# A change to a kernel

A Trainium2 kernel in raw Bass. Each change is traced through the code before it is run; then its result is given, and at the end why.

## The inputs

The reference program's inputs, by name, type and shape:

~~~text
x: float32 [32, 32, 256]
ctx_512: float32 [32, 257, 128]
L0_xattn_Wq: float32 [256, 256]
L0_xattn_bq: float32 [256]
L0_xattn_Wk: float32 [128, 256]
L0_xattn_bk: float32 [256]
L0_xattn_Wv: float32 [128, 256]
L0_xattn_bv: float32 [256]
L0_xattn_Wo: float32 [256, 256]
L0_xattn_bo: float32 [256]
L0_attn_gain: float32 []
L0_attn_w_q: float32 [256, 256]
L0_attn_w_k: float32 [256, 256]
L0_attn_w_v: float32 [256, 256]
L0_attn_w_o: float32 [256, 256]
L0_ffn_gate_w: float32 [8, 256]
L0_ffn_beta: float32 [8]
L0_ffn_gate_proj_w: float32 [8, 256, 512]
L0_ffn_up_proj_w: float32 [8, 256, 512]
L0_ffn_down_proj_w: float32 [8, 512, 256]
L0_ffn_shared_gate_w: float32 [1, 256, 512]
L0_ffn_shared_up_w: float32 [1, 256, 512]
L0_ffn_shared_down_w: float32 [1, 512, 256]
~~~

## The kernel

This version passes the check below. Parts that the changes do not touch are left out, as marked.

~~~python
import concourse.bass as bass
from concourse import mybir
from contextlib import ExitStack
F32 = mybir.dt.float32
F32R = mybir.dt.float32r
F16 = mybir.dt.float16
I32 = mybir.dt.int32
U32 = mybir.dt.uint32
ALU = mybir.AluOpType
ACT = mybir.ActivationFunctionType
AX = mybir.AxisListType
B, S, E = 32, 32, 256
LK, C = 257, 128
H, D = 16, 16
NE, M = 8, 512
P = 128
TOK = B * S
NT = TOK // P
SPT = P // S
G = 4
UW = 65
VP = 66
WW = 264
WD = WW + 16
TILES = (2 * TOK + NE * (P - 1)) // P
LN_EPS = 1e-5
# ... lines 27 to 33 stand in the diff
RW = E + 8
NR = 7
NV = 6
W4T = 3
def perceiver_kernel(nc, a, out, xs_dram, u_dram):
    ctx = ExitStack()
    with ctx:
        def sb(name, shape, dt=F32, stack=ctx):
            return stack.enter_context(nc.sbuf_tensor(name, shape, dt))
# ... lines 43 to 45 left out
        bank = [quad[:, i, :] for i in range(4)] + [ctx.enter_context(nc.psum_tensor(f"bank{i}", [P, 512], F32)) for i in range(4, 8)]
        ident = sb("ident", [P, P])
        ident16 = sb("ident16", [P, P], F16)
        head_mask = sb("head_mask", [P, 8, 16])
        tri = sb("tri", [P, P])
        far_f = [sb(f"far_f{i}", [P, P]) for i in range(2)]
        far = [sb(f"far{i}", [P, P], F16) for i in range(2)]
        ones = sb("ones", [P, P])
# ... lines 54 to 56 left out
        shift_c = sb("shift_c", [P, 1])
        pad_row = sb("pad_row", [P, RW])
        acc = sb("acc", [P, NT, E])
# ... lines 60 to 63 left out
        wk = sb("wk", [P, E])
        wv = sb("wv", [P, E])
        wo = sb("wo", [P, 2, E])
        bqkv = sb("bqkv", [P, 3, 2])
# ... lines 68 to 74 stand in the diff
        xnT = sb("xnT", [P, 2, TOK], F32, st)
        x = sb("x", [P, NT, E], F32, st)
# ... lines 77 to 88 stand in the diff
        prob = [sb(f"prob{i}", [P, G, LK], F32, sa) for i in range(4)]
        cTs = sb("cT", [P, 8 * LK], F32, sa)
        cT = [cTs[:, 4 * LK * i:4 * LK * (i + 1)].rearrange("p (b n) -> p b n", b=4) for i in range(2)]
        oT = cTs[:, 0:2 * TOK].rearrange("p (h n) -> p h n", h=2)
        qm = [sb(f"qm{i}", [P, 2, 4, S, 4], F32, sa) for i in range(2)]
        kT = [sb(f"kT{i}", [P, 2, LK], F32, sa) for i in range(3)]
        v_hi = [sb(f"v_hi{i}", [P, 2, G, VP], F16, sa) for i in range(NV)]
        v_lo = [sb(f"v_lo{i}", [P, 2, G, VP], F16, sa) for i in range(NV)]
        negmax = [sb(f"negmax{i}", [P, G], F32, sa) for i in range(4)]
        p16 = [sb(f"p16{i}", [P, 2, 2, 2, 256], F16, sa) for i in range(2)]
        pT = [sb(f"pT{i}", [P, 2, 8, P], F16, sa) for i in range(3)]
        un = [sb(f"un{i}", [P, WW], F32, sa) for i in range(4)]
        wide = [sb(f"wide{i}", [P, 4 * WD], F32, sa) for i in range(2)]
        den = [sb(f"den{i}", [P, G, 4], F32, sa) for i in range(2)]
        cat = [sb(f"cat{i}", [P, E], F32, sa) for i in range(2)]
        ccT = [sb(f"ccT{i}", [P, 2, P], F32, sa) for i in range(2)]
        clT = sb("clT", [P, B], F32, sa)
        clb = sb("clb", [P, B, S], F32, sa)
        bo_f = sb("bo_f", [P, E], F32, sa)
        wss = sb("wss", [P, 4, 2], F32, sa)
        wsc = sb("wsc", [P, 4, 2], F32, sa)
        sa.close()
        sc = ExitStack()
        wdn = sb("wdn", [P, NE, 4, E], F32, sc)
# ... lines 113 to 121 left out
        lg = sb("lg", [P, NT, NE], F32, sc)
        sel = sb("sel", [P, NT, NE], F32, sc)
# ... lines 124 to 126 left out
        oh = sb("oh", [P, 2, NT, NE], F32, sc)
        both = sb("both", [P, NT, NE], F32, sc)
        tmp = sb("tmp", [P, 2, NT, NE], F32, sc)
        gate = sb("gate", [P, 2, NT], F32, sc)
        before = sb("before", [P, NE, NT + 1], F32, sc)
        cz = sb("cz", [P, NE, NT + 1], F32, sc)
        cm = sb("cm", [P, NE, NT + 1], F32, sc)
        slot = sb("slot", [P, NT, NE], F32, sc)
        cmpk = sb("cmpk", [P, NE, 8], F32, sc)
        ntile = sb("ntile", [P, NE], F32, sc)
        tend = sb("tend", [P, NE + 1], F32, sc)
        cmpj = sb("cmpj", [P, 24, NE], F32, sc)
# ... lines 139 to 143 left out
        wgu = sb("wgu", [P, NE, 2, 2, M], F32, sc)
# ... lines 145 to 155 left out
        sr.close()
        def s_(names):
            return [sem(n) for n in names.split()]
        ld_x, ld_w, ld_m, ld_b, ld_s, ld_e, ld_d, xs_pad = s_("ld_x ld_w ld_m ld_b ld_s ld_e ld_d xs_pad")
# ... lines 160 to 166 stand in the diff
        id_ok, mask_ok, id16_ok, cl_ok, v_ones = s_("id_ok mask_ok id16_ok cl_ok v_ones")
        ln1_stat, ln1_dev = s_("ln1_stat ln1_dev")
        w4_sq, w4_rt, w4_n, w4_ps, w4_ok = s_("w4_sq w4_rt w4_n w4_ps w4_ok")
        LNT_ps, lnt_out, Q_ps, qm_ok = s_("LNT_ps lnt_out Q_ps qm_ok")
        K0_ps, K1_ps, k0_out, k1_out, V_ps, v_his, v_los = s_("K0_ps K1_ps k0_out k1_out V_ps v_his v_los")
        S_ps, mx, exps, p_his, p_los, p_last = s_("S_ps mx exps p_his p_los p_last")
        U_ps, u_out = s_("U_ps u_out")
        turned = s_("turned0 turned1 turned2")
        un_out = s_("un_out0 un_out1 un_out2 un_out3")
        wide_in = s_("wide_in0 wide_in1")
# ... lines 177 to 184 stand in the diff
        stored = sem("stored")
        wh_g, wh_u, wl_g, wl_u, xh_ok, yr_out = s_("wh_g wh_u wl_g wl_u xh_ok yr_out")
        N_BIAS = 3
# ... lines 188 to 199 left out
        def pair(p):
            return slice(2 * p * P, (2 * p + 2) * P)
        def qk_bank(t):
            return bank[(0, 1, 2, 0, 5, 6, 6, 7)[t]]
        def vt_bank(p):
# ... lines 205 to 210 stand in the diff
                def context(g):
                    sp.dma_start(cT[g % 2][:, :, :], a["ctxT"][g]).then_inc(ld_c[g % 2], 16)
                sp.dma_start(x[:, 0:1, :], x_rows[:, 0:1, :]).then_inc(ld_x0, 16)
# ... lines 214 to 221 left out
                sp.dma_start(clT[:, :], a["clT"]).then_inc(ld_g, 16)
                sp.dma_start(gwT[:, :, :], a["gwT"]).then_inc(ld_g, 16)
# ... lines 224 to 237 left out
                for n in range(B):
                    t, j = divmod(n, 4)
                    if n + 1 < B:
# ... lines 241 to 251 left out
                sp.dma_start(sgu[:, 0, :, :], a["L0_ffn_shared_gate_w"].rearrange("a (k p) m -> p (a k) m", p=P)).then_inc(ld_s, 16)
                sp.dma_start(sgu[:, 1, :, :], a["L0_ffn_shared_up_w"].rearrange("a (k p) m -> p (a k) m", p=P)).then_inc(ld_s, 16)
                sp.dma_start(sdn[:, :, :], a["L0_ffn_shared_down_w"].rearrange("a (k p) n -> p (a k) n", p=P)).then_inc(ld_s, 16)
                sp.wait_ge(pool_k, 3)
                sp.dma_start(xs_dram.rearrange("(j p) e -> p j e", p=P),
                             pad_row[:, :].rearrange("p (a e) -> p a e", a=1).to_broadcast([P, TILES, RW])).then_inc(xs_pad, 16)
                for e in range(NE):
                    sp.dma_start(wgu[:, e, 0, :, :], a["L0_ffn_gate_proj_w"][e].rearrange("(k p) m -> p k m", p=P)).then_inc(ld_e, 16)
                    sp.dma_start(wgu[:, e, 1, :, :], a["L0_ffn_up_proj_w"][e].rearrange("(k p) m -> p k m", p=P)).then_inc(ld_e, 16)
                sp.wait_ge(W2_ps, NT)
                for e in range(NE):
# ... lines 263 to 265 left out
                for t in range(NT):
                    sp.wait_ge(y_out, t + 1)
                    sp.dma_start(out_rows[:, t, :], acc[:, t, :]).then_inc(stored, 16)
                    if t == NT // 2:
                        sp.wait_ge(scat, 16 * 2 * NT)
# ... lines 271 to 280 left out
            def _(pool):
                links = [0]
                def link(ins):
                    links[0] += 1
                    ins.then_inc(pool_c, 1)
                    pool.wait_ge(pool_c, links[0])
                link(pool.memset(ident[:, :], 0.0))
                pool.affine_select(out=ident[:, :], in_=ident[:, :], compare_op=ALU.not_equal, fill=1.0,
# ... lines 289 to 293 left out
                link(pool.affine_select(out=head_mask[:, :, :], in_=head_mask[:, :, :], compare_op=ALU.is_ge, fill=0.0,
                                        base=15, pattern=[[16, 8], [0, 16]], channel_multiplier=-1))
                pool.tensor_tensor(out=mask4[:, :], in0=head_mask[:, 0:4, 0], in1=head_mask[:, 4:8, 0], op=ALU.add).then_inc(mask_ok, 1)
# ... lines 297 to 305 stand in the diff
                pool.dma_start(bo[:, :], a["L0_xattn_bo"].partition_broadcast(P)).then_inc(ld_b, 16)
                pool.dma_start(beta[:, :], a["L0_ffn_beta"].partition_broadcast(P)).then_inc(ld_b, 16)
                pool.dma_start(gain[:, :], a["L0_attn_gain"].partition_broadcast(P)).then_inc(ld_b, 16)
# ... lines 309 to 312 left out
                def split(n, h):
# ... lines 314 to 317 left out
                    pool.tensor_scalar(out=p16[n % 2][:, h, 0, :, :], in0=prob[n % 4][:, h2, 0:256], scalar1=1.0, scalar2=0.0,
                                       op0=ALU.mult, op1=ALU.add).then_inc(p_his, 1)
                    pool.wait_ge(p_his, 2 * n + h + 1)
                    pool.tensor_tensor(out=p16[n % 2][:, h, 1, :, :], in0=prob[n % 4][:, h2, 0:256], in1=p16[n % 2][:, h, 0, :, :],
                                       op=ALU.subtract).then_inc(p_los, 1)
                def bias(t):
                    pool.wait_ge(ln_rows, t + 1)
                    pool.tensor_tensor(out=x[:, t, :], in0=x[:, t, :], in1=bo_f[:, :], op=ALU.add).then_inc(res_bias, 1)
                def far_factor(i, step):
# ... lines 327 to 329 left out
                    elif step < 5:
                        link(pool.affine_select(out=head, in_=head, compare_op=ALU.not_equal, fill=(1.0, FAR)[i], base=-S * (step - 1),
                                                pattern=[[-1, 8], [0, 16]], channel_multiplier=1))
                    elif step < 9:
                        link(pool.affine_select(out=far_f[i][:, :], in_=far_f[i][:, :], compare_op=ALU.not_equal, fill=(1.0, -FAR)[i],
                                                base=-(S * (step - 5) + 8), pattern=[[0, P]], channel_multiplier=1))
                    else:
                        pool.tensor_copy(far[i][:, :], far_f[i][:, :]).then_inc(far_ok, 1)
                for n in range(B):
# ... lines 339 to 342 left out
                    pool.tensor_copy(un[j][:, 4 * UW:WW], prob[n % 4][:, :, 256:257].rearrange("p g a -> p (g a)")).then_inc(p_last, 1)
                    if n == 3:
                        pool.wait_ge(ld_g, 32)
                        pool.tensor_copy(clb[:, :, :], clT[:, :].rearrange("p (b a) -> p b a", a=1).to_broadcast([P, B, S])).then_inc(cl_ok, 1)
                    if n in (8, 9):
                        pool.wait_ge(w4_rt, 1)
                        for w in (2 * n - 16, 2 * n - 15):
                            for o in range(2):
                                pool.tensor_scalar(out=wraw[:, w, o, :], in0=wraw[:, w, o, :], scalar1=wsc[:, w, o:o + 1], scalar2=1.0,
                                                   op0=ALU.mult, op1=ALU.mult).then_inc(w4_n, 1)
# ... lines 353 to 360 left out
                pool.wait_ge(slot_ok, 1)
                pool.wait_ge(xs_pad, 16)
                pool.wait_ge(info_ok, 1)
                for t in range(NT):
                    for r in range(2):
                        pool.indirect_dma_start(xs_dram, bass.IndirectOffsetOnAxis(ap=sl_i[:, r, t:t + 1], axis=0),
                                                xrows[:, t, :], None).then_inc(scat, 16)
# ... lines 368 to 374 left out
            def _(act):
                def copy(o, i):
                    return act.activation(o, i, ACT.Copy)
# ... lines 378 to 381 left out
                def n2_out_(p):
                    act.wait_ge(N2_ps, p + 1)
                    copy(xnT[:, :, pair(p)], bank[6][:, :].rearrange("p (k n) -> p k n", k=2)).then_inc(n2_out, 1)
                def n3_out_(p):
                    act.wait_ge(N3_ps, p + 1)
                    copy(xnT[:, :, pair(p)], bank[2 + p % 2][:, :].rearrange("p (k n) -> p k n", k=2)).then_inc(n3_out, 1)
                def qk_out_(t):
                    act.wait_ge(QK_ps, t + 1)
                    wait(act, ss_ok, t - 1)
                    act.activation(sq[t % 2][:, :], qk_bank(t)[:, :], ACT.Square).then_inc(sq_ok, 1)
                    copy(qk[:, t, :], qk_bank(t)[:, :]).then_inc(qk_out, 1)
# ... lines 393 to 398 stand in the diff
                    act.activation(rn[:, tiles, :], ss[:, tiles, :], ACT.Sqrt).then_inc(rt_ok, 1)
                def weights_(t):
                    act.wait_ge(SB_ps, t + 1)
                    if t == 0:
                        act.wait_ge(p_los, 2 * B)
                        act.wait_ge(p_last, B)
                    elif t >= 4:
                        act.wait_ge(OB_ps, t - 3)
                    act.activation(prob[t % 4][:, :, 0:256], quad[:, :, 0:256], ACT.Exp, bias=shift_c[:, 0:1]).then_inc(exb, 1)
# ... lines 408 to 414 left out
                def v_hi_(m):
                    act.wait_ge(V_ps, m + 1)
                    wait(act, U_ps, m - NV + 1)
                    copy(v_hi[m % NV][:, :, :, 0:64].rearrange("p t g d -> p (t g) d"), bank[5][:, :].rearrange("p (n d) -> p n d", d=64)).then_inc(v_his, 1)
                def lnt_out_(t):
                    act.wait_ge(LNT_ps, t + 1)
                    copy(xnT[:, :, t * P:(t + 1) * P], bank[4][:, 0:2 * P].rearrange("p (k n) -> p k n", k=2)).then_inc(lnt_out, 1)
                def cc_out_(t):
                    act.wait_ge(CC_ps, t + 1)
                    copy(ccT[t % 2][:, :, :], bank[4][:, 0:2 * P].rearrange("p (k n) -> p k n", k=2)).then_inc(cc_out, 1)
                def exp_(m, h):
# ... lines 426 to 429 left out
                    for g in (2 * h, 2 * h + 1):
                        act.activation(prob[m % 4][:, g, :], quad[:, g, 0:LK], ACT.Exp, bias=negmax[m % 4][:, g:g + 1]).then_inc(exps, 1)
                def u_out_(n):
                    act.wait_ge(U_ps, n + 1)
                    wait(act, un_out[n % 4], 16 * (n // 4))
                    copy(un[n % 4][:, 0:4 * UW], bank[7][:, 0:4 * UW]).then_inc(u_out, 1)
# ... lines 436 to 459 left out
                for n in range(B - 3):
# ... lines 461 to 463 left out
                    if n + 4 < B:
# ... lines 465 to 467 left out
                    if n + 4 < B:
                        k_out(n + 4, 1)
                    exp_(n + 3, 1)
                    if n + 4 < B:
# ... lines 472 to 485 left out
                    if t in (W4T, W4T + 1) and j < 2:
                        i = 2 * (t - W4T) + j
                        act.wait_ge(w4_ps, i + 1)
                        copy(w4T[:, i % 2, 2 * (i // 2):2 * (i // 2) + 2, :], bank[4][:, :].rearrange("p (w o) -> p w o", w=2)).then_inc(w4_ok, 1)
                    if n == B - 5:
# ... lines 491 to 496 left out
                u_out_(B - 3)
                qk_out_(2)
                u_out_(B - 2)
# ... lines 500 to 505 left out
                u_out_(B - 1)
                weights_(0)
                qk_out_(5)
                weights_(1)
# ... lines 510 to 532 stand in the diff
                    wait(act, hid_ok, q - 1)
                    act.activation(sg[s][:, :], bank[2 * s][:, :], ACT.Silu).then_inc(silu_ok, 1)
                def hidden(q):
                    act.wait_ge(HT_ps, q + 1)
                    wait(act, Y_ps, q - 1)
                    copy(hT[q % 2][:, :, :], bank[5][:, :].rearrange("p (k n) -> p k n", k=4)).then_inc(ht_out, 1)
                def high(k):
                    e = act.value_load(te_i[0:1, k:k + 1], min_val=0, max_val=NE - 1)
                    if k > 0:
                        act.wait_ge(GU_ps, NT + k - 1)
                    for n in range(2):
                        copy(wh[k % 2][:, n, :, :], wgu[:, bass.ds(e, 1), n, :, :].rearrange("p a k m -> p (a k) m")).then_inc((wh_g, wh_u)[n], 1)
# ... lines 545 to 552 left out
                for q in range(NT - 1):
                    silu(q + 1)
                    hidden(q)
                    if q == NT - 3:
                        act.wait_ge(te_ok, 1)
                        act.wait_ge(ld_e, 16 * 2 * NE)
                        high(0)
                    if q == 0:
                        act.wait_ge(gl_ok, 1)
                        act.activation(gate[:, :, :], gate[:, :, :], ACT.Exp, scale=-1.0).then_inc(ge_ok, 1)
# ... lines 563 to 572 left out
            def _(dve):
                links = [0]
                def link(ins):
                    links[0] += 1
                    ins.then_inc(dve_c, 1)
                    dve.wait_ge(dve_c, links[0])
                def tt(o, i0, i1, op):
                    return dve.tensor_tensor(out=o, in0=i0, in1=i1, op=op)
# ... lines 581 to 590 left out
                def masked_q(t):
                    dve.wait_ge(Q_ps, t + 1)
                    wait(dve, S_ps, 8 * (t - 1))
                    for f in range(2):
                        dve.scalar_tensor_tensor(out=qm[t % 2][:, f, :, :, :].rearrange("p b q h -> p (b q) h"),
# ... lines 596 to 598 left out
                                                 op0=ALU.add, op1=ALU.mult).then_inc(qm_ok, 1)
# ... lines 600 to 607 left out
                def sums_(t):
                    dve.wait_ge(wide_in[t % 2], 16 * (t // 2 + 1))
                    total, plast = sums(t)
                    link(tt(den[t % 2][:, :, :], total, plast, ALU.add))
                    dve.reciprocal(den[t % 2][:, :, :], den[t % 2][:, :, :]).then_inc(den_ok, 1)
                def last_key(t):
                    dve.wait_ge(VL_ps, t + 1)
                    tt(cat[t % 2][:, :].rearrange("p (g h d) -> p g h d", g=G, h=4), bank[4][:, 0:E].rearrange("p (g h d) -> p g h d", g=G, h=4),
                       sums(t)[1].rearrange("p g (h a) -> p g h a", a=1).to_broadcast([P, G, 4, D]), ALU.mult).then_inc(vl_out, 1)
                def cat_(t):
# ... lines 618 to 620 left out
                    link(tt(c4, c4, diag(t), ALU.add))
                    tt(c4, c4, den[t % 2][:, :, :].rearrange("p g (h a) -> p g h a", a=1).to_broadcast([P, G, 4, D]), ALU.mult).then_inc(cat_ok, 1)
                def x2_(t):
                    dve.wait_ge(WO_ps, t + 1)
                    dve.wait_ge(res_bias, t + 1)
                    tt(x[:, t, :], x[:, t, :], bank[4][:, 0:E], ALU.add).then_inc(x2_ok, 1)
# ... lines 627 to 629 left out
                def first_rows(t):
                    dve.tensor_scalar(out=xn[:, t, :], in0=x[:, t, :], scalar1=ln_mv[:, t, 0:1], scalar2=ln_rs[:, t:t + 1],
                                      op0=ALU.subtract, op1=ALU.mult).then_inc(ln_rows, 1)
# ... lines 633 to 636 left out
                def invert(i, signal, span):
                    tiles = slice(*span)
                    dve.wait_ge(signal, i + 1)
                    link(dve.reciprocal(ln_rs[:, tiles], ln_rs[:, tiles]))
                def norm_rows(t, signal):
                    dve.tensor_scalar(out=xn[:, t, :], in0=x[:, t, :], scalar1=ln_mv[:, t, 0:1], scalar2=ln_rs[:, t:t + 1],
                                      op0=ALU.subtract, op1=ALU.mult).then_inc(signal, 1)
# ... lines 644 to 646 left out
                def scales(g):
# ... lines 648 to 650 left out
                    link(dve.tensor_scalar(out=r, in0=r, scalar1=D ** -0.5, scalar2=MP_EPS, op0=ALU.mult, op1=ALU.add))
                    link(dve.reciprocal(r, r))
                    link(dve.scalar_tensor_tensor(out=rw[:, tiles, :], in0=r[:, :, 0:H], scalar=S ** -0.5, in1=r[:, :, H:2 * H],
                                                  op0=ALU.mult, op1=ALU.mult))
                def qn_(t):
                    dve.wait_ge(qk_out, t + 1)
                    tt(heads(qk[:, t, 0:E]), heads(qk[:, t, 0:E]), rw[:, t, :].rearrange("p (h a) -> p h a", a=1).to_broadcast([P, H, D]),
# ... lines 658 to 667 stand in the diff
                    dve.scalar_tensor_tensor(out=x[:, t, :], in0=xn[:, t, :], scalar=MP_MIX, in1=x[:, t, :], op0=ALU.mult,
                                             op1=ALU.add).then_inc(x3_ok, 1)
                def x3_stats(t):
                    dve.wait_ge(x3_ok, t + 1)
# ... lines 672 to 679 left out
                dve.tensor_copy(ident16[:, :], ident[:, :]).then_inc(id16_ok, 1)
# ... lines 681 to 698 left out
                for n in range(B - 3):
# ... lines 700 to 711 left out
                    if n + 4 < B:
# ... lines 713 to 715 left out
                    if n == 0:
                        dve.wait_ge(BO_ps, 1)
                        dve.wait_ge(ld_b, 16 * N_BIAS)
                        tt(bo_f[:, :], bank[4][:, 0:E], bo[:, :], ALU.add).then_inc(bo_ok, 1)
                    if n == 5:
                        dve.wait_ge(w4_dev, 1)
                        link(dve.tensor_scalar(out=wsc[:, :, :], in0=wsc[:, :, :], scalar1=E ** -0.5, scalar2=MP_EPS, op0=ALU.mult, op1=ALU.add))
                        link(dve.reciprocal(wsc[:, :, :], wsc[:, :, :]))
                        dve.tensor_scalar(out=wsc[:, :, :], in0=wsc[:, :, :], scalar1=gain[:, 0:1], scalar2=E ** -0.5, op0=ALU.mult,
                                          op1=ALU.mult).then_inc(w4_rt, 1)
# ... lines 726 to 761 left out
                o_(0)
                x2_(NT - 1)
                x2_stats(NT - 1)
                dve.wait_ge(x2_st, NT)
                gather(SPANS[2], n2_stat)
                o_(1)
# ... lines 768 to 793 stand in the diff
                invert(0, n3_dev, SPANS[0])
                norm_rows(0, n3_rows)
                norm_rows(1, n3_rows)
                o_(6)
                norm_rows(2, n3_rows)
                norm_rows(3, n3_rows)
                x3_(5)
                x3_stats(5)
                gather(SPANS[1], n3_stat)
                o_(7)
                x3_(6)
# ... lines 805 to 808 left out
                x3_(7)
                x3_stats(7)
                gather(SPANS[2], n3_stat)
                invert(2, n3_dev, SPANS[2])
                norm_rows(6, n3_rows)
# ... lines 814 to 821 stand in the diff
                link(last)
                for t in range(NT):
                    last = dve.max_index(tidx[:, t, :], top[:, t, :], sel[:, t, :])
                link(last)
                link(dve.tensor_copy(tix[:, :, :], tidx[:, :, 0:2].rearrange("p t r -> p r t")))
                for r in range(2):
                    last = tt(oh[:, r, :, :], iota_f[:, 0:NE].rearrange("p (a e) -> p a e", a=1).to_broadcast([P, NT, NE]),
                              tix[:, r, :].rearrange("p (t a) -> p t a", a=1).to_broadcast([P, NT, NE]), ALU.is_equal)
                link(last)
                tt(both[:, :, :], oh[:, 0, :, :], oh[:, 1, :, :], ALU.add).then_inc(both_ok, 1)
                for r in range(2):
                    last = tt(tmp[:, r, :, :], oh[:, r, :, :], lg[:, :, :], ALU.mult)
                link(last)
                dve.tensor_reduce(gate[:, :, :], tmp[:, :, :, :], axis=AX.X, op=ALU.add).then_inc(gl_ok, 1)
                def up(q):
# ... lines 837 to 840 left out
                    tt(hid[s][:, :], sg[s][:, :], bank[2 * s + 1][:, :], ALU.mult).then_inc(hid_ok, 1)
# ... lines 842 to 845 left out
                link(dve.tensor_scalar(out=sel[:, 0, :], in0=iota_f[:, 0:8], scalar1=float(P), scalar2=None, op0=ALU.mult))
                up(0)
                dve.wait_ge(RK_ps, 1)
                link(dve.tensor_copy(cz[:, :, 1:NT + 1], bank[4][:, 64:128].rearrange("p (t e) -> p e t", t=NT)))
                link(dve.tensor_tensor_scan(before[:, :, :].rearrange("p e t -> p (e t)"), cm[:, :, :].rearrange("p e t -> p (e t)"),
                                            cz[:, :, :].rearrange("p e t -> p (e t)"), 0.0, ALU.mult, ALU.add))
                link(tt(cmpk[:, :, :], before[:, :, NT:NT + 1].to_broadcast([P, NE, 8]),
                        sel[:, 0:1, :].to_broadcast([P, NE, 8]), ALU.is_gt))
                link(dve.tensor_reduce(ntile[:, :], cmpk[:, :, :], axis=AX.X, op=ALU.add))
                link(dve.tensor_tensor_scan(tend[:, 1:NE + 1], ones[:, 0:NE], ntile[:, :], 0.0, ALU.mult, ALU.add))
                link(dve.tensor_scalar(out=sel[:, 1, :], in0=tend[:, 0:NE], scalar1=float(P), scalar2=None, op0=ALU.mult))
                link(tt(slot[:, :, :], before[:, :, 0:NT].rearrange("p e t -> p t e"), sel[:, 1:2, :].to_broadcast([P, NT, NE]), ALU.add))
                link(tt(slot[:, :, :], slot[:, :, :], bank[4][:, 128:192].rearrange("p (t e) -> p t e", t=NT), ALU.add))
                for r in range(2):
                    last = tt(tmp[:, r, :, :], oh[:, r, :, :], slot[:, :, :], ALU.mult)
                link(last)
                link(dve.tensor_reduce(sl_f[:, :, :], tmp[:, :, :, :], axis=AX.X, op=ALU.add))
                dve.tensor_copy(sl_i[:, :, :], sl_f[:, :, :]).then_inc(slot_ok, 1)
                up(1)
                dve.wait_ge(ge_ok, 1)
# ... lines 866 to 868 left out
                dve.reciprocal(xrows[:, :, E + 3:E + 5].rearrange("p t r -> p r t"), gate[:, :, :]).then_inc(info_ok, 1)
                link(tt(cmpj[:, :, :], iota_f[:, 0:24].rearrange("p (j a) -> p j a", a=1).to_broadcast([P, 24, NE]),
                        tend[:, 1:NE + 1].rearrange("p (a e) -> p a e", a=1).to_broadcast([P, 24, NE]), ALU.is_ge))
                link(dve.tensor_reduce(te_f[:, :], cmpj[:, :, :], axis=AX.X, op=ALU.add))
                dve.tensor_scalar(out=te_i[:, :], in0=te_f[:, :], scalar1=float(NE - 1), scalar2=None, op0=ALU.min).then_inc(te_ok, 1)
                def xt_(k):
                    dve.wait_ge(XT_ps, k + 1)
                    row = xrow[k % NR]
                    dve.scalar_tensor_tensor(out=ghit[k % 2][:, :], in0=row[:, E + 1:E + 3], scalar=te_f[:, k:k + 1], in1=row[:, E + 3:E + 5],
                                             op0=ALU.is_equal, op1=ALU.mult).then_inc(g_hit, 1)
# ... lines 879 to 885 left out
                def y_(q):
                    s = q % 2
                    dve.wait_ge(Y_ps, q + 1)
                    tt(acc[:, q, :], x[:, q, :], bank[6 + s][:, 0:E], ALU.add).then_inc(y_out, 1)
# ... lines 890 to 896 left out
                for q in range(1, NT - 1):
# ... lines 898 to 901 left out
                    if q == NT - 3:
                        dve.wait_ge(te_ok, 1)
                        dve.wait_ge(scat, 16 * 2 * NT)
# ... lines 905 to 914 left out
            def _(pe):
                def mm(o, l, r, first=True, last=True):
                    return pe.matmul(o, l, r, start=first, stop=last)
                def k_(m, f):
# ... lines 919 to 926 left out
                    mm(bank[6 + f][:, 0:LK], wk[:, f * P:(f + 1) * P], cT[m // 4 % 2][:, m % 4, :]).then_inc((K0_ps, K1_ps)[f], 1)
# ... lines 928 to 932 left out
                def s_(m, h):
                    t, j = divmod(m, 4)
                    pe.wait_ge((k0_out, k1_out)[h], m + 1)
                    if j == 0:
                        pe.wait_ge(qm_ok, 2 * t + h + 1)
                    if m > 0:
                        pe.wait_ge(exps, 4 * (m - 1) + 2 * h + 2)
                    for r in range(2):
                        rows = slice(64 * r, 64 * r + 64)
                        last = mm(quad[:, 2 * h + r, 0:LK], qm[t % 2][rows, h, j, :, :].rearrange("p q h -> p (q h)"), kT[m % 3][rows, h, :])
                    last.then_inc(S_ps, 1)
                def u_(n):
                    pe.wait_ge(turned[n % 3], 32 * (n // 3 + 1))
                    pe.wait_ge(v_los, n + 1)
                    pe.wait_ge(k1_out, min(n + 4, B))
# ... lines 948 to 956 left out
                def lnt_(t):
                    pe.wait_ge(ln_rows, t + 1)
# ... lines 959 to 974 left out
                def vl_(t):
                    pe.wait_ge(cl_ok, 1)
                    mm(bank[4][:, 0:E], clb[:, 4 * t:4 * t + 4, :].rearrange("f b s -> f (b s)"), wv[:, :]).then_inc(VL_ps, 1)
# ... lines 978 to 1034 left out
                def n2_(p):
                    pe.wait_ge(n2_rows, 2 * p + 2)
                    if p == 0:
                        pe.wait_ge(k0_out, B)
# ... lines 1039 to 1041 left out
                def qk_(t):
                    pe.wait_ge(n2_out, t // 2 + 1)
                    if t < 3:
                        pe.wait_ge(exps, 4 * B)
                    elif t == 3:
                        pe.wait_ge(qk_out, 1)
                    elif t == 4:
                        pe.wait_ge(v_los, B)
                    elif t == 7:
                        pe.wait_ge(x3_ok, 1)
                    for k in range(2):
                        last = mm(qk_bank(t)[:, :], xnT[:, k, t * P:(t + 1) * P], w4T[:, k, 0:2, :].rearrange("p w o -> p (w o)"), k == 0, k == 1)
                    last.then_inc(QK_ps, 1)
                def vt_(p):
                    if p == 2:
                        pe.wait_ge(u_out, B)
                    elif p == 3:
                        pe.wait_ge(qk_out, 7)
                    else:
                        pe.wait_ge((exps, vt_out)[p], (4 * B, 1)[p])
                    for h in range(2):
                        for k in range(2):
                            last = mm(vt_bank(p)[:, h * 256:(h + 1) * 256], w4T[:, k, 2, h * P:(h + 1) * P], xnT[:, k, pair(p)], k == 0, k == 1)
                    last.then_inc(VT_ps, 1)
                def sb_(t):
                    pe.wait_ge(qn_ok, t + 1)
                    if t == 0:
                        pe.wait_ge(far_ok, 2)
                        pe.wait_ge(qk_out, 4)
                        pe.wait_ge(vt_out, 2)
                    else:
                        pe.wait_ge(exb, t)
                    for h in range(2):
                        for b in range(4):
                            rows = slice(S * b, S * b + S)
                            mm(quad[:, b, h * P:(h + 1) * P], far[0][rows, :], far[1][rows, :], True, False)
                        for b in range(4):
                            rows = slice(S * b, S * b + S)
                            last = mm(quad[:, b, h * P:(h + 1) * P], qk[rows, t, E + h * P:E + (h + 1) * P], qk[rows, t, h * P:(h + 1) * P], False, True)
                    last.then_inc(SB_ps, 1)
# ... lines 1082 to 1088 stand in the diff
                    else:
                        pe.wait_ge(o_out, t - 1)
# ... lines 1091 to 1099 stand in the diff
                        pe.wait_ge(vt_out, 3)
                    elif t == 1:
                        pe.wait_ge(qk_out, NT)
                    elif t == 2:
                        pe.wait_ge(vt_out, NT // 2)
                    else:
                        pe.wait_ge(x3_ok, t - 1)
                    for k in range(2):
                        last = mm(w2_bank(t)[:, 0:E], oT[:, k, t * P:(t + 1) * P], w4T[:, k, 3, :], k == 0, k == 1)
                    last.then_inc(W2_ps, 1)
                def n3_(p):
                    pe.wait_ge(n3_rows, 2 * p + 2)
                    if p == 0:
                        pe.wait_ge(exb, NT)
# ... lines 1114 to 1128 stand in the diff
                def up_half(q, n):
                    s = q % 2
                    if n == 0:
                        wait(pe, silu_ok, q - 1)
                    else:
                        wait(pe, hid_ok, q - 1)
                    o = bank[2 * s + n][:, :]
                    if q < NT:
                        for k in range(2):
                            last = mm(o, xnT[:, k, q * P:(q + 1) * P], sgu[:, n, k, :], k == 0, k == 1)
                    else:
                        if n == 0:
                            pe.wait_ge(xt_out, q - NT + 1)
                        pe.wait_ge((wl_g, wl_u)[n], q - NT + 1)
                        for k in range(2):
                            mm(o, xh[s][:, k, :], wh[s][:, n, k, :], k == 0, False)
                            mm(o, xh[s][:, k, :], wl[s][:, n, k, :], False, False)
                            last = mm(o, xl[s][:, k, :], wh[s][:, n, k, :], False, k == 1)
                    last.then_inc(G_ps if n == 0 else GU_ps, 1)
                def hidden(q):
                    pe.wait_ge(hid_ok, q + 1)
                    wait(pe, ht_out, q)
                    for k in range(4):
                        last = pe.transpose(bank[5][:, k * P:(k + 1) * P], hid[q % 2][:, k * P:(k + 1) * P], ident[:, :])
                    last.then_inc(HT_ps, 1)
                def down(q):
# ... lines 1155 to 1158 left out
                    for k in range(4):
# ... lines 1160 to 1163 left out
                        last = mm(bank[6 + s][:, 0:E], hT[s][:, k, :], r, k == 0, k == 3)
                    last.then_inc(Y_ps, 1)
                def rows(k):
                    pe.wait_ge(row_in[k % NR], (k // NR + 1) * 16)
                    wait(pe, xt_out, k)
                    for f in range(2):
                        last = pe.transpose(bank[4][:, f * P:(f + 1) * P], xrow[k % NR][:, f * P:(f + 1) * P], ident[:, :])
# ... lines 1171 to 1188 left out
                s_(1, 0)
                s_(1, 1)
# ... lines 1191 to 1196 left out
                s_(2, 0)
                s_(2, 1)
                pe.wait_ge(v_ones, 2 * NV)
                for n in range(B - 3):
                    s_(n + 3, 0)
                    u_(n)
                    if n + 4 < B:
                        k_(n + 4, 0)
                    s_(n + 3, 1)
                    inner(n)
                    if n + 4 < B:
# ... lines 1208 to 1210 left out
                    if n == B - 5:
# ... lines 1212 to 1215 left out
                inner(B - 3)
                qk_(1)
                vt_(0)
                u_(B - 3)
                inner(B - 2)
                qk_(2)
                u_(B - 2)
# ... lines 1223 to 1228 left out
                u_(B - 1)
                sb_(0)
                qk_(5)
                sb_(1)
                vt_(2)
                pe.wait_ge(x2_ok, NT - 1)
                vl_(NT - 1)
# ... lines 1236 to 1252 stand in the diff
                sb_(5)
# ... lines 1254 to 1281 stand in the diff
                for q in range(NT - 1):
                    up_half(q + 1, 0)
                    hidden(q)
                    if q == NT - 2:
                        rows(0)
                    up_half(q + 1, 1)
                    down(q)
                pe.wait_ge(te_ok, 1)
                for k in range(-1, TILES):
                    q = NT + k
                    if k + 1 < TILES:
                        up_half(q + 1, 0)
# ... lines 1294 to 1297 left out
                    if k + 1 < TILES:
                        up_half(q + 1, 1)
                    if k == 0:
                        pe.wait_ge(ld_d, 16 * NE)
                    down(q)
_INS = ['x', 'L0_xattn_Wq', 'L0_xattn_Wk', 'L0_xattn_Wv', 'L0_xattn_Wo', 'L0_xattn_bo', 'L0_attn_gain', 'L0_attn_w_q', 'L0_attn_w_k', 'L0_attn_w_v', 'L0_attn_w_o',
        'L0_ffn_beta', 'L0_ffn_gate_proj_w', 'L0_ffn_up_proj_w', 'L0_ffn_down_proj_w',
        'L0_ffn_shared_gate_w', 'L0_ffn_shared_up_w', 'L0_ffn_shared_down_w']
def kernel(**inputs):
    import numpy as _np
# ... lines 1308 to 1310 left out
    nc = _bacc.Bacc("TRN2", target_bir_lowering=False, num_devices=1)
    arrays, aps = {}, {}
    given = {name: _np.asarray(inputs[name]) for name in _INS}
# ... lines 1314 to 1320 stand in the diff
        if v.ndim == 0:
            v = v.reshape(1)
        arrays[f"in_{name}"] = v
# ... lines 1324 to 1329 left out
    return r.results[0]["out_0"][0:TOK].reshape(B, S, E)
~~~

## The check

Each version is built for the chip and then run in the instruction-level simulator with its race detector on. The run must end, and the outputs must be finite and agree with the reference within bounds. A version can fail by a data race, a semaphore race, a deadlock, NaN or inf, wrong values, a read of memory that it has not written, or a refusal by the build. The simulator fills memory that was never written with NaN and refuses most reads of bytes that still belong to an earlier tile.

## Change 1, to the kernel above

~~~diff
--- before.py
+++ after.py
@@ -27,7 +27,6 @@
 MP_EPS = 1e-4
 MP_MIX = 0.5 / (0.5 ** 2 + 0.5 ** 2) ** 0.5
 ATT_SHIFT = -20.0
-VW = S + 1
 EARLY = 6
 SPANS = ((0, 4), (4, 6), (6, 8))
 FAR = 16384.0
@@ -68,7 +67,7 @@
         mask4 = sb("mask4", [P, 4])
         bo = sb("bo", [P, E])
         gain = sb("gain", [P, 1])
-        gwT = sb("gwT", [P, 2, NE])
+        gwT = sb("gwT", [P, 2, S])
         beta = sb("beta", [P, NE])
         st = ExitStack()
         w4T = sb("w4T", [P, 2, 4, E], F32, st)
@@ -77,12 +76,12 @@
         xrows = sb("xrows", [P, NT, RW], F32, st)
         xn = xrows[:, :, 0:E]
         sa = ExitStack()
-        vT = sb("vT", [P, 2, B, VW], F32, sa)
+        vT = sb("vT", [P, 2, B, S], F32, sa)
         sq = [sb(f"sq{i}", [P, 512], F32, sa) for i in range(2)]
         ss = sb("ss", [P, NT, 32], F32, sa)
         rn = sb("rn", [P, NT, 32], F32, sa)
         rw = sb("rw", [P, NT, H], F32, sa)
-        rden = [sb(f"rden{i}", [P, 8], F32, sa) for i in range(2)]
+        rden = [sb(f"rden{i}", [P, E], F32, sa) for i in range(2)]
         qk = sb("qk", [P, NT, 512], F32, sa)
         wraw = qk[:, 0:4, :].rearrange("p w (o n) -> p w o n", o=2)
         wsq = qk[:, 4:8, :].rearrange("p w (o n) -> p w o n", o=2)
@@ -160,7 +159,7 @@
         ld_x0, ld_q, ld_k, ld_v, ld_g = s_("ld_x0 ld_q ld_k ld_v ld_g")
         ld_c = s_("ld_c0 ld_c1")
         pool_k, pool_c, dve_c, act_c = s_("pool_k pool_c dve_c act_c")
-        ln_rows, vt_ones = s_("ln_rows vt_ones")
+        ln_rows, ones_ok = s_("ln_rows ones_ok")
         n2_stat, n2_dev, n2_rows, N2_ps, n2_out = s_("n2_stat n2_dev n2_rows N2_ps n2_out")
         n3_stat, n3_dev, n3_rows, N3_ps, n3_out = s_("n3_stat n3_dev n3_rows N3_ps n3_out")
         res_bias = sem("res_bias")
@@ -177,8 +176,8 @@
         VL_ps, vl_out, cat_ok, CC_ps, cc_out, WO_ps, x2_ok, x2_st, BO_ps, bo_ok = s_("VL_ps vl_out cat_ok CC_ps cc_out WO_ps x2_ok x2_st BO_ps bo_ok")
         eps_ok, w4_dev, den_ok = s_("eps_ok w4_dev den_ok")
         QK_ps, qk_out, sq_ok, ss_ok, rt_ok, VT_ps, vt_out = s_("QK_ps qk_out sq_ok ss_ok rt_ok VT_ps vt_out")
-        qn_ok, SB_ps, exb, far_ok, OB_ps, o_out, W2_ps, x3_ok = s_("qn_ok SB_ps exb far_ok OB_ps o_out W2_ps x3_ok")
-        LG_ps, both_ok, RK_ps, gl_ok, ge_ok, te_ok, slot_ok, scat = s_("LG_ps both_ok RK_ps gl_ok ge_ok te_ok slot_ok scat")
+        qn_ok, SB_ps, exb, far_ok, OB_ps, on_ok, OT_ps, o_out, W2_ps, x3_ok = s_("qn_ok SB_ps exb far_ok OB_ps on_ok OT_ps o_out W2_ps x3_ok")
+        LG_ps, lg_out, LGT_ps, both_ok, RK_ps, gl_ok, ge_ok, te_ok, slot_ok, scat = s_("LG_ps lg_out LGT_ps both_ok RK_ps gl_ok ge_ok te_ok slot_ok scat")
         row_in = s_("row_in0 row_in1 row_in2 row_in3 row_in4 row_in5 row_in6")
         g_hit, g_sel, added, info_ok = s_("g_hit g_sel added info_ok")
         XT_ps, xt_out, G_ps, GU_ps, silu_ok, hid_ok, HT_ps, ht_out, Y_ps, y_out = s_("XT_ps xt_out G_ps GU_ps silu_ok hid_ok HT_ps ht_out Y_ps y_out")
@@ -205,6 +204,8 @@
             return bank[(3, 3, 7, 6)[p]]
         def w2_bank(t):
             return bank[7 if t == 0 else 6 + t % 2]
+        def ob_bank(t):
+            return bank[5 - t % 2]
         with nc.Block() as block:
             @block.sync
             def _(sp):
@@ -297,9 +298,9 @@
                 for i in range(NV):
                     for v, one in ((v_hi, 1.0), (v_lo, 0.0)):
                         pool.memset(v[i][:, :, :, UW - 1:UW], one).then_inc(v_ones, 1)
-                for ap, v in ((ones, 1.0), (tri, 1.0), (shift_c, ATT_SHIFT)):
+                for ap, v in ((tri, 1.0), (shift_c, ATT_SHIFT)):
                     link(pool.memset(ap[:, :], v))
-                pool.memset(vT[:, :, :, S:VW], 1.0).then_inc(vt_ones, 1)
+                pool.memset(ones[:, :], 1.0).then_inc(ones_ok, 1)
                 link(pool.affine_select(out=tri[:, :], in_=tri[:, :], compare_op=ALU.is_ge, fill=0.0,
                                         base=-1, pattern=[[1, P]], channel_multiplier=-1))
                 pool.iota(iota_i[:, :], pattern=[[1, 32]], base=0, channel_multiplier=0).then_inc(pool_k, 1)
@@ -393,6 +394,9 @@
                 def vt_out_(p):
                     act.wait_ge(VT_ps, p + 1)
                     copy(vT[:, :, 8 * p:8 * p + 8, 0:S], vt_bank(p)[:, :].rearrange("p (h b s) -> p h b s", h=2, b=8)).then_inc(vt_out, 1)
+                def ot_out_(t):
+                    act.wait_ge(OT_ps, t + 1)
+                    copy(oT[:, :, t * P:(t + 1) * P], ob_bank(t)[:, 0:E].rearrange("p (k n) -> p k n", k=2)).then_inc(o_out, 1)
                 def root(g):
                     tiles = slice(*SPANS[g])
                     act.wait_ge(ss_ok, SPANS[g][1])
@@ -510,23 +514,35 @@
                 vt_out_(2)
                 cc_out_(NT - 1)
                 weights_(2)
+                ot_out_(0)
                 deviation(n2_stat, n2_dev, 2, SPANS[2])
                 weights_(3)
+                ot_out_(1)
                 root(1)
                 n2_out_(3)
+                ot_out_(2)
                 qk_out_(6)
                 qk_out_(7)
                 root(2)
                 vt_out_(3)
-                for t in range(4, NT):
-                    weights_(t)
+                ot_out_(3)
+                weights_(4)
+                weights_(5)
+                weights_(6)
+                ot_out_(4)
+                weights_(7)
+                ot_out_(5)
                 deviation(n3_stat, n3_dev, 0, SPANS[0])
+                ot_out_(6)
                 n3_out_(0)
                 n3_out_(1)
+                ot_out_(7)
                 deviation(n3_stat, n3_dev, 1, SPANS[1])
                 n3_out_(2)
                 deviation(n3_stat, n3_dev, 2, SPANS[2])
                 n3_out_(3)
+                act.wait_ge(LG_ps, 1)
+                copy(acc[:, 0, :], bank[4][:, 0:E]).then_inc(lg_out, 1)
                 def silu(q):
                     s = q % 2
                     act.wait_ge(G_ps, q + 1)
@@ -658,10 +674,8 @@
                        ALU.mult).then_inc(qn_ok, 1)
                 def o_(t):
                     dve.wait_ge(OB_ps, t + 1)
-                    blk = bank[5 - t % 2][:, 0:8 * VW].rearrange("p (n v) -> p n v", n=8)
-                    link(dve.reciprocal(rden[t % 2][:, :], blk[:, :, S]))
-                    tt(oT[:, :, t * P:(t + 1) * P].rearrange("p h (b s) -> p h b s", b=4), blk[:, :, 0:S].rearrange("p (h b) s -> p h b s", h=2),
-                       rden[t % 2][:, :].rearrange("p (h b a) -> p h b a", h=2, a=1).to_broadcast([P, 2, 4, S]), ALU.mult).then_inc(o_out, 1)
+                    link(dve.reciprocal(rden[t % 2][:, :], ob_bank(t)[:, E:2 * E]))
+                    tt(acc[:, t, :], ob_bank(t)[:, 0:E], rden[t % 2][:, :], ALU.mult).then_inc(on_ok, 1)
                 def x3_(t):
                     dve.wait_ge(W2_ps, t + 1)
                     link(tt(xn[:, t, :], xn[:, t, :], w2_bank(t)[:, 0:E], ALU.add))
@@ -768,26 +782,26 @@
                 invert(2, n2_dev, SPANS[2])
                 norm_rows(6, n2_rows)
                 norm_rows(7, n2_rows)
+                o_(2)
                 x3_(0)
-                o_(2)
                 scales(1)
                 qn_(4)
                 qn_(5)
                 o_(3)
+                x3_(1)
                 ss_(6)
                 ss_(7)
                 scales(2)
-                x3_(1)
                 qn_(6)
                 qn_(7)
                 x3_(2)
                 x3_stats(0)
                 x3_stats(1)
                 x3_stats(2)
+                o_(4)
                 x3_(3)
                 x3_stats(3)
                 gather(SPANS[0], n3_stat)
-                o_(4)
                 o_(5)
                 x3_(4)
                 x3_stats(4)
@@ -814,8 +828,9 @@
                 norm_rows(7, n3_rows)
                 dve.wait_ge(pool_k, 1)
                 link(dve.tensor_copy(iota_f[:, :], iota_i[:, :]))
-                dve.wait_ge(LG_ps, 1)
-                link(dve.tensor_copy(lg[:, :, :], bank[4][:, 0:NT * NE].rearrange("p (t e) -> p t e", t=NT)))
+                dve.wait_ge(LGT_ps, 1)
+                link(dve.tensor_copy(lg[:, :, :].rearrange("p (g c) e -> p g c e", c=2),
+                                     bank[4][:, E:2 * E].rearrange("p (c g n) -> p g c n", c=2, g=4)[:, :, :, 0:NE]))
                 link(tt(sel[:, :, :], lg[:, :, :], beta[:, :].rearrange("p (a e) -> p a e", a=1).to_broadcast([P, NT, NE]), ALU.add))
                 for t in range(NT):
                     last = dve.max(top[:, t, :], sel[:, t, :])
@@ -1082,7 +1097,7 @@
                 def ob_(t):
                     pe.wait_ge(vt_out, t // 2 + 1)
                     if t == 0:
-                        pe.wait_ge(vt_ones, 1)
+                        pe.wait_ge(ones_ok, 1)
                         pe.wait_ge(qk_out, 5)
                     elif t == 1:
                         pe.wait_ge(x2_ok, NT)
@@ -1091,9 +1106,15 @@
                     pe.wait_ge(exb, t + 1)
                     for h in range(2):
                         for b in range(4):
-                            n = 4 * h + b
-                            last = mm(bank[5 - t % 2][:, n * VW:(n + 1) * VW], prob[t % 4][:, b, h * P:(h + 1) * P], vT[:, h, 4 * t + b, :])
+                            mm(ob_bank(t)[S * b:S * b + S, h * P:(h + 1) * P], vT[:, h, 4 * t + b, :], prob[t % 4][:, b, h * P:(h + 1) * P])
+                    for b in range(4):
+                        last = mm(ob_bank(t)[S * b:S * b + S, E:2 * E], ones[:, 0:S], prob[t % 4][:, b, 0:E])
                     last.then_inc(OB_ps, 1)
+                def ot_(t):
+                    pe.wait_ge(on_ok, t + 1)
+                    for k in range(2):
+                        last = pe.transpose(ob_bank(t)[:, k * P:(k + 1) * P], acc[:, t, k * P:(k + 1) * P], ident[:, :])
+                    last.then_inc(OT_ps, 1)
                 def w2_(t):
                     pe.wait_ge(o_out, t + 1)
                     if t == 0:
@@ -1114,15 +1135,19 @@
                     elif p > 1:
                         pe.wait_ge(n3_out, p - 1)
                     transposed(bank[2 + p % 2], p).then_inc(N3_ps, 1)
-                def lg_(t):
-                    pe.wait_ge(n3_out, t // 2 + 1)
-                    if t == 0:
-                        pe.wait_ge(ld_g, 32)
-                        pe.wait_ge(o_out, NT)
+                def lg_():
+                    pe.wait_ge(n3_out, NT // 2)
+                    pe.wait_ge(ld_g, 32)
+                    pe.wait_ge(o_out, NT)
                     for k in range(2):
-                        last = mm(bank[4][:, t * NE:(t + 1) * NE], xnT[:, k, t * P:(t + 1) * P], gwT[:, k, :], k == 0, k == 1)
-                    if t == NT - 1:
-                        last.then_inc(LG_ps, 1)
+                        for g in range(4):
+                            last = mm(bank[4][S * g:S * g + S, 0:E], gwT[:, k, :], xnT[:, k, pair(g)], k == 0, k == 1)
+                    last.then_inc(LG_ps, 1)
+                def lgt_():
+                    pe.wait_ge(lg_out, 1)
+                    for c in range(2):
+                        last = pe.transpose(bank[4][:, E + c * P:E + (c + 1) * P], acc[:, 0, c * P:(c + 1) * P], ident[:, :])
+                    last.then_inc(LGT_ps, 1)
                 te = {}
                 def expert(k):
                     te[k] = pe.value_load(te_i[0:1, k:k + 1], min_val=0, max_val=NE - 1)
@@ -1236,17 +1261,21 @@
                 ob_(0)
                 sb_(2)
                 cc_(NT - 1)
+                ot_(0)
                 wo_(NT - 1)
                 ob_(1)
                 sb_(3)
+                ot_(1)
                 w2_(0)
                 ob_(2)
                 n2_(3)
+                w2_(1)
+                ot_(2)
                 ob_(3)
                 qk_(6)
                 qk_(7)
                 vt_(3)
-                w2_(1)
+                ot_(3)
                 w2_(2)
                 sb_(4)
                 w2_(3)
@@ -1254,28 +1283,27 @@
                 ob_(4)
                 sb_(6)
                 ob_(5)
+                ot_(4)
+                sb_(7)
                 w2_(4)
-                sb_(7)
+                ot_(5)
                 ob_(6)
                 w2_(5)
                 n3_(0)
+                ot_(6)
                 ob_(7)
                 n3_(1)
                 w2_(6)
-                lg_(0)
-                lg_(1)
-                w2_(7)
-                lg_(2)
-                lg_(3)
-                n3_(2)
-                lg_(4)
-                lg_(5)
-                n3_(3)
+                ot_(7)
                 pe.wait_ge(ld_s, 16 * 3)
                 up_half(0, 0)
-                lg_(6)
-                lg_(7)
+                w2_(7)
+                n3_(2)
                 up_half(0, 1)
+                n3_(3)
+                lg_()
+                up_half(1, 0)
+                lgt_()
                 pe.wait_ge(both_ok, 1)
                 mm(bank[4][:, 64:128], ones[:, :], both[:, :, :].rearrange("p t e -> p (t e)"))
                 mm(bank[4][:, 128:192], tri[:, :], both[:, :, :].rearrange("p t e -> p (t e)")).then_inc(RK_ps, 1)
@@ -1314,7 +1342,7 @@
     c = _np.asarray(inputs["ctx_512"])
     given["ctxT"] = c.reshape(NT, 4, LK, C).transpose(0, 3, 1, 2)
     given["clT"] = c[:, LK - 1, :].T
-    given["gwT"] = _np.asarray(inputs["L0_ffn_gate_w"]).T.reshape(2, P, NE).transpose(1, 0, 2)
+    given["gwT"] = _np.pad(_np.asarray(inputs["L0_ffn_gate_w"]).T.reshape(2, P, NE).transpose(1, 0, 2), ((0, 0), (0, 0), (0, S - NE)))
     given["bqkv"] = _np.stack([_np.asarray(inputs["L0_xattn_" + n]).reshape(2, P) for n in ("bq", "bk", "bv")]).transpose(2, 0, 1)
     for name, v in given.items():
         v = _np.ascontiguousarray(v)
~~~

### Trace

1. Hunks in order.
 - Constant `VW` goes.
 - `gwT` grows from [P,2,8] to [P,2,32].
 - `vT` loses its ones column, and `rden` goes from [P,8] to [P,256].
 - Semaphore `vt_ones` becomes `ones_ok`; `on_ok`, `OT_ps`, `lg_out` and `LGT_ps` are new.
 - `ob_bank(t)` is bank 5 or 4.
 - The Pool memset of `ones` now signals `ones_ok`.
 - ACT gains `ot_out_`, which carries `o_out`, spread among the weights, and a copy of bank 4 to `acc[:,0,:]`.
 - DVE `o_` now divides into `acc[:,t,:]`; o_/x3_ calls move; `lg` is read from bank 4 columns 256:512.
 - PE `ob_` is reshaped, `ot_` is new, `lg_`/`lgt_` replace `lg_(t)`, and the issue order changes.
 - The host pads `gwT`.

2. Sizes. `gwT` adds 2*24*4 = 192 bytes, `rden` adds 2*248*4 = 1984, and `vT` loses 2*32*4 = 256. Growth is about 1.9 KiB; the full total cannot be formed because declarations are left out. `gwT` on the host is [P,2,8] padded by 24 to [P,2,32], matching the DMA. No fault here.

3. Are the new `ob_` operands legal? The stationary operand `vT[:, h, 4t+b, :]` is 128 by 32, the moving operand is 128 by 128, and the output is partitions 32b to 32b+32, columns 128h onwards. For b=3 the output starts at 96, a column tile position named in the Trainium skill's TensorE page. The denominators use `ones[:, 0:S]`, 256 columns at 256:512, so one 2 KiB bank is filled exactly. Each matmul is a whole group, so no partial sum is lost when another start clears bits in the quadrant. Closed.

4. Who writes `ones` before the read? Pool `pool.memset(ones[:, :], 1.0).then_inc(ones_ok, 1)`; `ob_(0)` has `pe.wait_ge(ones_ok, 1)`. Closed for PE. The DVE scan that reads `ones` comes after `RK_ps`, which follows it.

5. Bank reuse of `ob_bank`. For t=0: bank 5 is written by `ob_(0)`, DVE reads it after OB_ps 1, `ot_(0)` writes columns 0:256 after `on_ok` 1, and ACT copies after OT_ps 1 and increments `o_out`. `ob_(2)` waits for `o_out` at t-1 = 1. For t=7: `ob_(7)` waits for 6, so `ot_out_(5)` has drained bank 4. `acc[:,t,:]` is written before `on_ok` t+1, on which `ot_` waits. These chains are closed.

6. The new PE order, with each wait checked against where its increment is made. PE runs `ob_(0) sb_(2) cc_(7) ot_(0) wo_(7) ob_(1) sb_(3) ot_(1) w2_(0) ob_(2) n2_(3) w2_(1) ot_(2) ob_(3) qk_(6) qk_(7) vt_(3) ot_(3)`. `ot_(0)` needs `on_ok` 1 from `o_(0)`, which needs only OB_ps 1. `ob_(1)` needs `x2_ok` 8 from DVE `x2_(7)`, after `wo_(7)`. `ot_(1)` needs `o_(1)`, which comes after the n2 gather. `w2_(0)` needs `o_out` 1, and `vt_out` 3 from `vt_out_(2)`, issued by ACT before `cc_out_(7)`. `ob_(2)` needs `exb` 3, from `weights_(2)` before `ot_out_(0)`. None of these blocks.

7. `w2_(1)` was after `vt_(3)` and now stands before `qk_(6)`. Can its waits be met there? The body reads `pe.wait_ge(o_out, t + 1)`, so `o_out` 2, supplied by `ot_out_(1)`. Then `elif t == 1: pe.wait_ge(qk_out, NT)`, with NT = 1024 // 128 = 8. The diff leaves that line alone.

8. Who brings `qk_out` to 8? The printed increment is in `qk_out_(t)`: `act.wait_ge(QK_ps, t + 1)` and then `copy(qk[:, t, :], ...).then_inc(qk_out, 1)`, one per tile. The eighth is `qk_out_(7)`, needing QK_ps 8. QK_ps is raised only by `last.then_inc(QK_ps, 1)` in `qk_(t)`, once per call. `qk_(6)` and `qk_(7)` are printed after `w2_(1)` on the same PE stream. Before `w2_(1)`, QK_ps can be at most 6, hence `qk_out` at most 6. The wait wants 8.

9. Could an unseen call supply the missing two? The left-out PE lines ahead of `w2_(1)` precede `u_(B-1)`; tiles 6 and 7 depend on `n2_(3)` rows, via `n2_out` at t//2+1 = 4, and `n2_(3)` sits just ahead of `w2_(1)`. So neither tile can have been multiplied earlier. ACT also lists `qk_out_(6)` and `qk_out_(7)` after `n2_out_(3)` and `ot_out_(2)`, and `ot_out_(2)` itself waits for OT_ps 3 from `ot_(2)`, again behind `w2_(1)`. The cycle is PE `w2_(1)` on ACT `qk_out_(7)` on PE `qk_(7)`. It is independent of timing.

10. The rest of PE, briefly. `up_half(1, 0)` is now issued ahead of `lgt_()`, while the unchanged loop `for q in range(NT - 1): up_half(q + 1, 0)` begins with `up_half(1, 0)` again. G_ps would reach 3 with bank 2 written twice, and `silu(2)`, waiting on G_ps 3, would not be ordered after the real write of bank 0. The second write of bank 2 has no wait on `silu_ok` 2 either. That is a data race on bank 2 and bank 0, but it lies far beyond `w2_(1)`.

11. `lg_`: four 32-partition outputs over 256 columns, with start at k=0 for each quadrant, so accumulation holds. `lgt_` transposes `acc[:,0,:]` after `lg_out`. With c selecting the tile within a pair and g the pair, the DVE read at columns 256 + 128c + 32g gives tile 2g+c, experts 0:8. Indexing is right.

12. Weighing. The circular wait at `w2_(1)` is certain on every schedule and is reached before the duplicated `up_half(1, 0)`. Nothing examined ahead of it shows a race or an illegal operand. The forecast is that the run will stop with PE at `qk_out` >= 8 while ACT waits on OT_ps 3.

Verdict before the run: it deadlocks (chance of passing: 2 in 100).

### Result

The version deadlocked.

~~~text
DeadlockException: Deadlock detected!
simulate(): machine quiescent with 27 timeline(s) still parked — deadlock:
  core 0 I-1890: parked on SemWait { wait: SyncWait { sync_type: semaphore, id: 198, ant_name: Some("OT_ps"), wait_mode: sem_ge_imm, wait_value: Some(3), wait_reg: None }, receive_overhead_ns: 8 }
  core 0 I-3250: parked on SemWait { wait: SyncWait { sync_type: semaphore, id: 196, ant_name: Some("OB_ps"), wait_mode: sem_ge_imm, wait_value: Some(4), wait_reg: None }, receive_overhead_ns: 7 }
  core 0 I-401: parked on SemWait { wait: SyncWait { sync_type: semaphore, id: 200, ant_name: Some("W2_ps"), wait_mode: sem_ge_imm, wait_value: Some(8), wait_reg: None }, receive_overhead_ns: 0 }
[cut]
~~~

## Why change 1 failed

Another version passed the same check. Against the failing version:

~~~diff
--- before.py
+++ after.py
@@ -788,10 +788,10 @@
                 qn_(4)
                 qn_(5)
                 o_(3)
-                x3_(1)
                 ss_(6)
                 ss_(7)
                 scales(2)
+                x3_(1)
                 qn_(6)
                 qn_(7)
                 x3_(2)
@@ -1269,12 +1269,12 @@
                 w2_(0)
                 ob_(2)
                 n2_(3)
-                w2_(1)
                 ot_(2)
                 ob_(3)
                 qk_(6)
                 qk_(7)
                 vt_(3)
+                w2_(1)
                 ot_(3)
                 w2_(2)
                 sb_(4)
@@ -1296,6 +1296,7 @@
                 w2_(6)
                 ot_(7)
                 pe.wait_ge(ld_s, 16 * 3)
+                pe.wait_ge(n3_out, 1)
                 up_half(0, 0)
                 w2_(7)
                 n3_(2)
@@ -1308,7 +1309,8 @@
                 mm(bank[4][:, 64:128], ones[:, :], both[:, :, :].rearrange("p t e -> p (t e)"))
                 mm(bank[4][:, 128:192], tri[:, :], both[:, :, :].rearrange("p t e -> p (t e)")).then_inc(RK_ps, 1)
                 for q in range(NT - 1):
-                    up_half(q + 1, 0)
+                    if q > 0:
+                        up_half(q + 1, 0)
                     hidden(q)
                     if q == NT - 2:
                         rows(0)
~~~

PE issues `n2_(3)`, `w2_(1)`, `ot_(2)`, `ob_(3)`, `qk_(6)`, `qk_(7)`. Inside `w2_(1)` the unchanged `elif t == 1: pe.wait_ge(qk_out, NT)` asks for 8. `qk_out` rises once per `qk_out_(t)`, after `QK_ps` reaches t + 1, so it cannot pass 6 while `qk_(6)` and `qk_(7)` stand behind that wait on the same engine.

The printed entries fit exactly. ACT is parked on `OT_ps` >= 3 in `ot_out_(2)`, so it is past `n2_out_(3)` and PE has finished `n2_(3)`. DVE is parked on `OB_ps` >= 4 in `o_(3)`, so `o_(2)` has run and `ot_(2)` has its `on_ok`. SP is parked on `W2_ps` >= 8. PE can therefore only be in `w2_(1)`, although its own entry is cut.

The deciding rule comes from the code: an engine cannot pass a wait whose increments depend on later instructions of its own stream. Hunk 2 of the repair puts `w2_(1)` after `vt_(3)` and cures it; the kernel before the change had that order. Moving `x3_(1)` is not needed for this by the printed waits. A chip would hang as well: the Trainium skill's page on debugging hangs names an unsatisfiable set of semaphore waits as a cause.

The trace in hindsight. The forecast was right. Steps 7 to 9 decided it, with the right count of 6 against 8. Step 8 rested partly on left-out PE lines, and step 9 closed that through `n2_(3)`. The result settles the deadlock. Step 10's doubled `up_half(1, 0)` was not run; the passing version removes it with `if q > 0:`. The trace missed one latent fault, not run either: `up_half(0, 0)` reads `xnT` tile 0 with no printed wait on `n3_out`, since the old `lg_(0)` that waited ahead of it is gone and `n3_(2)` and `n3_(3)`, whose waits on `n3_out` also stood ahead of it, now come after it. The passing version adds `pe.wait_ge(n3_out, 1)`.

To carry over. When a call is moved earlier on one engine, read every wait in its body, unchanged ones too, and count how many of the awaited increments depend on calls that now follow it on that engine. When a block such as `lg_(0)` is removed or moved, list the waits that later calls relied on.
